# A change to a kernel

A Trainium2 kernel in raw Bass. Each change is traced through the code before it is run; then its result is given, and at the end why.

## The inputs

From the reference program:

~~~python
kernel_name = 'mk_audio_tower_d1_tok_audfeat512_r4_7a1646'
~~~

The reference program's inputs, by name, type and shape:

~~~text
x: float32 [16, 750, 64]
L0_tok_kernel: float32 [9, 64, 128]
L0_tok_bias: float32 [128]
L0_attn_Wqkv: float32 [128, 384]
L0_attn_bqkv: float32 [384]
L0_attn_Wout: float32 [128, 128]
L0_attn_bout: float32 [128]
L0_attn_ln_gamma: float32 [128]
L0_attn_ln_beta: float32 [128]
L0_attn_decay_logits: float32 [8]
L0_ffn_W_router: float32 [128, 32]
L0_ffn_b_router: float32 [32]
L0_ffn_W_up: float32 [8, 128, 341]
L0_ffn_b_up: float32 [8, 341]
L0_ffn_W_down: float32 [32, 341, 128]
L0_ffn_b_down: float32 [32, 128]
~~~

## The kernel

This version passes the check below. Parts that the changes do not touch are left out, as marked.

~~~python
import concourse.bass as bass
from concourse import mybir
from contextlib import ExitStack
def audio_tower_kernel(nc, x, tok_w, tok_b, w_qkv, b_qkv, w_out, b_out, ln_g, ln_b, decay,
                       w_router, b_router, w_up, b_up, w_down, b_down, out):
    f32, bf16, f16 = mybir.dt.float32, mybir.dt.bfloat16, mybir.dt.float16
    i32, u32 = mybir.dt.int32, mybir.dt.uint32
    ALU, ACT, AX = mybir.AluOpType, mybir.ActivationFunctionType, mybir.AxisListType
    NB, L, CIN = x.shape
    TAPS, _, D = tok_w.shape
    LO = L - TAPS + 1
    C = 106
    NC = LO // C
    XC = (L - 1) // NC
    H = decay.shape[0]
    E = D // H
    E1 = E + 1
    N = NB * LO
    NJ = NB * NC
    NE = w_router.shape[1]
    NG = w_up.shape[0]
    GS = NE // NG
    F = w_up.shape[2]
    CAP = N // NE
    FC = 114
    SL = 124
    ROW = D + NE
    SEG = 128 // NE
    JS = NJ // SEG
    HALF = [(0, 4), (4, NC)]
    QH = LO // 2
    LAM = 1.0 / (1.0 + 1e-07)
    EPS_W, EPS_LN, EPS_DEN = 1e-07, 1e-05, 1e-05
    assert NC * C == LO and XC * NC == L - 1 and CAP * NE == N and 3 * FC == F + 1
    ctx = ExitStack()
    with ctx:
        def sb(name, shape, dt=f32):
            return ctx.enter_context(nc.sbuf_tensor(name, shape, dt))
        def pb(name):
            return ctx.enter_context(nc.psum_tensor(name, [128, 512], f32))
        def sem(name):
            return ctx.enter_context(nc.semaphore(name))
        rows = nc.dram_tensor("token_rows", (N, ROW), f32, kind="Internal").ap()
        ident = sb("ident", [128, 128])
        ones = sb("ones", [128, 1])
        zero_w = sb("zero_w", [128, 128])
        wc = sb("wc", [128, (TAPS + 1) // 2, D])
# ... lines 48 to 72 left out
        sq2 = sb("sq2", [128, L - 1])
        sq4 = sb("sq4", [128, LO])
        wnorm = sb("wnorm", [C, 4, NC])
        y = sb("y", [C, NC, D])
        hres = sb("hres", [C, 2, NC, D])
# ... lines 78 to 81 left out
        rs1 = sb("rs1", [C, NC])
        hn = sb("hn", [C, NC, D])
        hnT = sb("hnT", [128, LO])
        tqk = sb("tqk", [128, 2, LO])
        eqk = sb("eqk", [128, 2, LO])
# ... lines 87 to 89 left out
        kd = sb("kd", [128, 2, LO])
        kt = sb("kt", [C, 2, NC, D])
        v1 = sb("v1", [C, 2, NC, H, E1])
        P = sb("P", [C, 2, H, C])
# ... lines 94 to 131 left out
        before = sb("before", [NJ, NJ], bf16)
# ... lines 133 to 148 left out
        act = sb("act", [FC, 2, 3, CAP])
        yw = sb("yw", [SL, 2, 3, D])
        pa = [pb("pa0"), pb("pa1")]
        ps = [pb("ps0"), pb("ps1")]
        po = pb("po")
        pst = pb("pst")
        pc = [pb("pc0"), pb("pc1")]
        p_xg, p_up, p_dn, p_small, p_dcum, p_cum = pa[0], [pa[1], ps[0], ps[1]], po, pst, pc[0], pc[1]
        names = """weights_in consts_pool consts_dve lam_exp lam_done decays_done
            xt_ps xt_sb sq_done wsum_ps wsum_sb wnorm_done scale_step conv_ps tanh_done ybias_done h_done
            stats1  ve1_done rs1_done hn_done hnt_ps hnt_sb qk_ps t_sb e_sb emin_done f_done qd_done qb_done
            kd_done v_ps v_sb kt_ps kt_sb s_ps p0_done p1_raw p1_done o_ps st_ps stm_done state_done den_step o_done
            ot_ps ot_sb wo_ps z_done stats2  ve2_done rs2_done zn_done zg_done hb_done h2_done
            stats3  ve3_done rs3_done hn2_done h2t_ps h2t_sb r_ps lg_done lmax_done lsub_done lexp_done
            lsum_done lrec_done probs_done probs_row
            held_sync held_pool held_act bup_in
            seg_ps seg_act seg_dve bit_step hits_done hits_ps thr_step thr_ps thr_done
            mask_done cnt_ps cnt_sb cex_ps cex_sb dcum_ps dcum_sb reach_done cum_ps inside_done idx_ps wrap_done idx_done
            xgt_ps gcol_done xgt_sb up_ps act_done dn_ps yw_done eps1_done eps2_done eps3_done""".split()
        S = {n: sem(n) for n in names}
        x_in = [sem("x_in0"), sem("x_in1")]
        w_in = [sem("w_in0"), sem("w_in1")]
        x_got = [sem("x_got0"), sem("x_got1")]
        y_out = sem("y_out")
        h2_out = [sem("h2_out0"), sem("h2_out1")]
        row_out = [sem("row_out0"), sem("row_out1")]
        class Batch:
            def __init__(self, m, par):
                self.m, self.par = m, par
            def count(self, per, k, back=0):
                return self.m * (2 * per) + (per * (self.par - back) + k)
            def index(self):
                return self.m * 2 + self.par
        def need(eng, s, value):
            if isinstance(value, int) and value <= 0:
                return
            eng.wait_ge(S[s] if isinstance(s, str) else s, value)
        def chunks(half):
            return range(*HALF[half])
        def hold(eng, s, value):
            if isinstance(value, int) and value <= 0:
                return
            eng.wait_ge(S[s] if isinstance(s, str) else s, value)
            eng.sem_inc(S["held_sync" if eng is nc.sync else "held_pool" if eng is nc.gpsimd else "held_act"])
        ORDER = [("C", "o"), ("S", 0), ("A", "x"), ("C", "w"), ("S", 1), ("V", 0), ("A", "w"), ("C", "z"),
                 ("S", 2), ("V", 1), ("A", "conv0"), ("A", "scale"), ("C", "norm"), ("S", 3), ("V", 2),
                 ("A", "conv1"), ("A", "h0"), ("C", "hn"), ("S", 4), ("V", 3), ("A", "h1"), ("C", "t"),
                 ("S", 5), ("V", 4), ("A", "hn"), ("C", "r"), ("S", 6), ("V", 5), ("A", "hnT"), ("C", "max"),
                 ("V", 6), ("A", "qk"), ("C", "soft"), ("A", "v"), ("A", "kt")]
        PEEL_IN, TAIL = 4, 2
        def run(eng, part):
            def iteration(M, p, a, b, c):
                before = Batch(M, 0) if p else Batch(M - 1, 1)
                batch = {"A": Batch(M, p), "S": before, "V": before, "C": Batch(M - 1, p)}
                for stage, what in ORDER:
                    if {"A": a, "S": b, "V": b, "C": c}[stage]:
                        part(stage, what, batch[stage])
            for i in range(PEEL_IN):
                iteration(i // 2, i % 2, True, i >= 1, i >= 2)
            with eng.Fori(PEEL_IN // 2, NB // 2) as M:
                for p in range(2):
                    iteration(M, p, True, True, True)
            for i in range(NB, NB + TAIL):
                iteration(i // 2, i % 2, False, i < NB + 1, True)
        SEG_BANKS = [pa[0], pa[1], ps[0], ps[1], pc[0], pc[1], po]
        class Expert:
            def __init__(self, m, k):
                self.m, self.k = m + k // 4, k % 4
                self.par = k % 2
            def count(self, per, k, back=0):
                return self.m * (4 * per) + (per * (self.k - back) + k)
            def half(self, back=0):
                return self.m * 2 + (self.k // 2 + 1 - back)
            def index(self):
                return self.m * 4 + self.k
        ORDER2 = [("I", "mask"), ("F", "x"), ("I", "cnt"), ("F", "up"), ("I", "reach"), ("I", "cum"),
                  ("F", "down"), ("I", "idx"), ("F", "out")]
        def run2(eng, part):
            def iteration(M, p, i_on, f_on):
                expert = {"I": Expert(M, p), "F": Expert(M, p - 2) if p >= 2 else Expert(M - 1, p + 2)}
                for stage, what in ORDER2:
                    if {"I": i_on, "F": f_on}[stage]:
                        part(stage, what, expert[stage])
# ... lines 232 to 240 left out
        def _(eng):
# ... lines 242 to 255 left out
            def part(stage, what, b):
                if (stage, what) == ("A", "x"):
                    hold(eng, "xt_ps", b.count(2, 2, back=2))
                    for t in range(2):
                        eng.dma_start(xw[:, b.par, :, t * CIN:(t + 1) * CIN],
                                      x[b.index(), t:t + L - 1, :].rearrange("(c p) d -> p c d", p=XC)
                                      ).then_inc(x_in[b.par], 16)
                if (stage, what) == ("C", "hn"):
                    hold(eng, "h2_done", b.count(2, 2))
                    eng.dma_start(out[b.index(), :, :].rearrange("(c p) d -> p c d", p=C),
                                  h2[:, b.par, :, :]).then_inc(h2_out[b.par], 16)
                if (stage, what) == ("C", "soft"):
                    hold(eng, "hn2_done", b.count(2, 2))
                    hold(eng, "probs_row", b.count(1, 1))
                    eng.dma_start(rows[bass.ds(b.index() * LO, LO), :].rearrange("(c p) d -> p c d", p=C),
                                  row[:, b.par, :, :]).then_inc(row_out[b.par], 16)
            run(eng, part)
            for g in range(NG):
                for k in range(3):
                    n = FC if k < 2 else FC - 1
                    eng.dma_start(bup[0:n, g, k:k + 1], b_up[g, k * FC:k * FC + n].unsqueeze(1)).then_inc(S["bup_in"], 16)
            def part2(stage, what, e):
                if (stage, what) == ("I", "mask"):
                    hold(eng, "up_ps", e.count(3, 3, back=2))
                    hold(eng, "dn_ps", e.count(1, 1, back=2))
                    w = wdn[:, e.par, :, :]
                    n = e.index()
                    eng.dma_start(wup[:, e.par, :], w_up[e.m, :, :]).then_inc(w_in[e.par], 16)
                    eng.dma_start(w[:, 0:2, :], w_down[n, 0:2 * FC, :].rearrange("(k p) d -> p k d", p=FC)
                                  ).then_inc(w_in[e.par], 16)
                    eng.dma_start(w[0:FC - 1, 2, :], w_down[n, 2 * FC:F, :]).then_inc(w_in[e.par], 16)
                    eng.dma_start(w[FC - 1:FC, 2, :], b_down[bass.ds(n, 1), :]).then_inc(w_in[e.par], 16)
# ... lines 288 to 290 left out
        def _(eng):
            made = [0]
            def step(ins):
                made[0] += 1
                ins.then_inc(S["consts_pool"], 1)
                eng.wait_ge(S["consts_pool"], made[0])
            eng.memset(ones[:, :], 1.0).then_inc(S["consts_pool"], 1)
            eng.memset(v1[:, :, :, :, :], 1.0).then_inc(S["consts_pool"], 1)
            eng.memset(expo[:, 0, :], -0.5).then_inc(S["consts_pool"], 1)
# ... lines 300 to 359 left out
            eng.wait_ge(S["decays_done"], 4)
            eng.tensor_scalar(dq[:, :], dq[:, :], float(E) ** -0.5, None, ALU.mult).then_inc(S["decays_done"], 1)
            eng.wait_ge(S["decays_done"], 5)
            def part(stage, what, b):
                if (stage, what) == ("A", "x"):
# ... lines 365 to 370 left out
                    need(eng, "sq_done", b.count(4, 2))
                    eng.tensor_tensor(sq4[:, :], sq2[:, 0:LO], sq2[:, 4:LO + 4], ALU.add).then_inc(S["sq_done"], 1)
                    need(eng, "sq_done", b.count(4, 3))
                    eng.tensor_tensor(sq4[CIN:128, :], sq4[CIN:128, :], sq[CIN:128, TAPS - 2:TAPS - 2 + LO],
                                      ALU.add).then_inc(S["sq_done"], 1)
                    hold(eng, "sq_done", b.count(4, 4))
                if (stage, what) == ("A", "w"):
                    need(eng, "wsum_sb", b.count(1, 1))
                    eng.tensor_tensor(wnorm[:, 1, :], wnorm[:, 0, :], expo[0:C, 1, :], ALU.pow).then_inc(S["wnorm_done"], 1)
                if (stage, what) == ("A", "h1"):
                    need(eng, "ve1_done", b.count(1, 1))
# ... lines 382 to 395 left out
                if (stage, what) == ("C", "z"):
# ... lines 397 to 400 left out
                    eng.tensor_tensor(rs2[:, :], ve2[:, :], expo[0:C, 0, :], ALU.pow).then_inc(S["rs2_done"], 1)
                if (stage, what) == ("C", "norm"):
                    need(eng, "ve3_done", b.count(1, 1))
                    need(eng, "hn2_done", b.count(2, 2, back=1))
# ... lines 405 to 409 left out
            for p in range(2):
                eng.wait_ge(h2_out[p], 16 * NB // 2)
                eng.wait_ge(row_out[p], 16 * NB // 2)
            out_rows = out.rearrange("b t d -> (b t) d")
            def rows_of(t):
                return SL if t < 2 else CAP - 2 * SL
            def part2(stage, what, e):
                if (stage, what) == ("I", "idx"):
# ... lines 418 to 420 left out
                    for t in range(3):
                        n = rows_of(t)
                        eng.indirect_dma_start(
                            out=xg[0:n, e.par, t, :], out_offset=None, in_=rows[:, :],
                            in_offset=bass.IndirectOffsetOnAxis(ap=idx[0:n, e.k, t:t + 1], axis=0)
                        ).then_inc(x_got[e.par], 16)
                if (stage, what) == ("F", "out"):
                    hold(eng, "yw_done", e.count(2, 2))
                    hold(eng, y_out, e.count(48, 0))
                    for t in range(3):
                        n = rows_of(t)
                        eng.indirect_dma_start(
                            out=out_rows, out_offset=bass.IndirectOffsetOnAxis(ap=idx[0:n, e.k, t:t + 1], axis=0),
                            in_=yw[0:n, e.par, t, :], in_offset=None, compute_op=ALU.add).then_inc(y_out, 16)
            run2(eng, part2)
        @block.scalar
        def _(eng):
            eng.wait_ge(S["weights_in"], 16 * N_WEIGHTS)
            eng.wait_ge(S["consts_pool"], N_CONSTS)
            eng.activation(lam[:, :], lam_in[:, :], ACT.Exp, scale=-1.0).then_inc(S["lam_exp"], 1)
            eng.activation(lam_row[:, :], lam_row_in[:, :], ACT.Exp, scale=-1.0).then_inc(S["lam_exp"], 1)
            def part(stage, what, b):
                if (stage, what) == ("A", "x"):
                    for half in range(2):
# ... lines 445 to 447 left out
                        need(eng, "conv_ps", b.count(2, 2, back=1))
                        eng.activation(xT[:, lo * XC:hi * XC], pa[half][:, 0:(hi - lo) * XC],
                                       ACT.Copy).then_inc(S["xt_sb"], 1)
                if (stage, what) in (("A", "h0"), ("A", "h1")):
                    need(eng, "scale_step", b.count(3, 3))
                    for half in [int(what[1])]:
                        need(eng, "conv_ps", b.count(2, half + 1))
                        need(eng, "h_done", b.count(2, half + 1, back=1))
                        for c in chunks(half):
                            k = c - HALF[half][0]
                            eng.activation(y[:, c, :], pa[half][0:C, k * D:(k + 1) * D], ACT.Tanh,
                                           scale=wnorm[:, 3, c:c + 1]).then_inc(S["tanh_done"], 1)
                if (stage, what) == ("A", "hnT"):
                    for half in range(2):
                        lo, hi = HALF[half]
                        need(eng, "hnt_ps", b.count(2, half + 1))
                        need(eng, "v_ps", b.count(2, 2, back=1))
                        eng.activation(hnT[:, lo * C:hi * C], pa[half][:, 0:(hi - lo) * C],
                                       ACT.Copy).then_inc(S["hnt_sb"], 1)
                if (stage, what) == ("A", "qk"):
                    for n in range(4):
                        w, half = n // 2, n % 2
                        need(eng, "qk_ps", b.count(4, n + 1))
                        need(eng, "f_done", b.count(4, n + 1, back=1))
                        cols = slice(half * QH, half * QH + QH)
                        eng.activation(tqk[:, w, cols], pa[half][:, 0:QH], ACT.Identity,
                                       bias=bqk[:, w:w + 1]).then_inc(S["t_sb"], 1)
                        need(eng, "t_sb", b.count(4, n + 1))
                        eng.activation(eqk[:, w, cols], tqk[:, w, cols], ACT.Exp).then_inc(S["e_sb"], 1)
                if (stage, what) == ("A", "kt"):
                    need(eng, "qd_done", b.count(1, 1))
                    need(eng, "s_ps", b.count(14, 14, back=2))
                    for j in range(4):
                        eng.activation(qb[:, b.par, j, :], qd[:, b.par, :], ACT.Copy, scale=head4[:, j:j + 1]
                                       ).then_inc(S["qb_done"], 1)
                if stage == "S":
# ... lines 484 to 495 left out
                if (stage, what) == ("C", "t"):
                    for half in range(2):
# ... lines 498 to 500 left out
                        eng.activation(h2T[:, lo * C:hi * C], pc[half][:, 0:(hi - lo) * C],
                                       ACT.Copy).then_inc(S["h2t_sb"], 1)
                if (stage, what) == ("C", "soft"):
                    need(eng, "lsub_done", b.count(1, 1))
                    eng.activation(lg[:, :, :], lg[:, :, :], ACT.Exp).then_inc(S["lexp_done"], 1)
# ... lines 506 to 511 left out
            def part2(stage, what, e):
                if (stage, what) == ("F", "x"):
                    need(eng, "xgt_ps", e.count(1, 1))
                    need(eng, "up_ps", e.count(3, 3, back=1))
                    eng.activation(xgT[:, :], p_xg[:, 0:CAP], ACT.Copy).then_inc(S["xgt_sb"], 1)
                if (stage, what) == ("F", "up"):
                    need(eng, "dn_ps", e.count(1, 1, back=2))
                    for k in range(3):
                        n = FC if k < 2 else FC - 1
                        hold(eng, "up_ps", e.count(3, k + 1))
                        eng.activation(act[0:n, e.par, k, :], p_up[k][0:n, 0:CAP], ACT.Silu,
                                       bias=bup[0:n, e.m, k:k + 1]).then_inc(S["act_done"], 1)
                if (stage, what) == ("I", "reach"):
                    need(eng, "dcum_ps", e.count(1, 1))
                    need(eng, "cum_ps", e.count(1, 1, back=1))
                    eng.activation(dcum[:, :, :], p_dcum[0:NJ, 0:2 * C].rearrange("p (h t) -> p h t", h=2),
                                   ACT.Copy).then_inc(S["dcum_sb"], 1)
            run2(eng, part2)
        @block.tensor
        def _(eng):
            eng.wait_ge(S["weights_in"], 16 * N_WEIGHTS)
            eng.wait_ge(S["consts_pool"], N_CONSTS)
            def part(stage, what, b):
                if (stage, what) == ("A", "x"):
                    need(eng, x_in[b.par], b.m * 32 + 32)
                    for half in range(2):
                        need(eng, "kt_sb", b.count(2, half + 1, back=1))
                        for c in chunks(half):
                            k = c - HALF[half][0]
                            mm = eng.transpose(pa[half][:, k * XC:(k + 1) * XC], xw[:, b.par, c, :], ident[0:XC, 0:XC])
                        mm.then_inc(S["xt_ps"], 1)
                if (stage, what) == ("A", "w"):
                    need(eng, "sq_done", b.count(4, 4))
                    need(eng, "xt_sb", b.count(2, 1))
                    for c in range(NC):
                        mm = eng.matmul(pa[0][0:C, c:c + 1], sq4[:, c * C:(c + 1) * C], ones[:, :], start=True, stop=True)
                    mm.then_inc(S["wsum_ps"], 1)
                if (stage, what) in (("A", "conv0"), ("A", "conv1")):
                    need(eng, "xt_sb", b.count(2, 2))
                    for half in [int(what[4])]:
                        if half == 0:
                            need(eng, "wsum_sb", b.count(1, 1))
                        for c in chunks(half):
                            k = c - HALF[half][0]
                            dst = pa[half][0:C, k * D:(k + 1) * D]
                            for t in range(4):
                                a = c * C + 2 * t
                                eng.matmul(dst, xT[:, a:a + C], wc[:, t, :], start=(t == 0), stop=False)
                            a = c * C + TAPS - 2
                            mm = eng.matmul(dst, xT[CIN:128, a:a + C], wc[CIN:128, 4, :], start=False, stop=True)
                        mm.then_inc(S["conv_ps"], 1)
                if (stage, what) == ("A", "hnT"):
                    for half in range(2):
                        need(eng, "hn_done", b.count(2, half + 1))
                        need(eng, "tanh_done", b.count(NC, HALF[half][1]))
                        for c in chunks(half):
                            k = c - HALF[half][0]
                            mm = eng.transpose(pa[half][:, k * C:(k + 1) * C], hn[:, c, :], ident[0:C, 0:C])
                        mm.then_inc(S["hnt_ps"], 1)
                if (stage, what) == ("A", "qk"):
                    for n in range(4):
                        w, half = n // 2, n % 2
                        need(eng, "hnt_sb", b.count(2, 2 if half or w else 1))
                        if w:
                            need(eng, "t_sb", b.count(4, half + 1))
                        eng.matmul(pa[half][:, 0:QH], wqkv[:, w * D:(w + 1) * D], hnT[:, half * QH:half * QH + QH],
                                   start=True, stop=True).then_inc(S["qk_ps"], 1)
                if (stage, what) == ("A", "v"):
                    for half in range(2):
                        need(eng, "t_sb", b.count(4, half + 3))
                        for c in chunks(half):
                            k = c - HALF[half][0]
                            mm = eng.matmul(pa[half][0:C, k * D:(k + 1) * D], hnT[:, c * C:(c + 1) * C],
                                            wqkv[:, 2 * D:3 * D], start=True, stop=True)
                        mm.then_inc(S["v_ps"], 1)
                if (stage, what) == ("A", "kt"):
                    need(eng, "f_done", b.count(4, 4))
                    for half in range(2):
                        need(eng, "v_sb", b.count(2, half + 1))
                        for c in chunks(half):
                            k = c - HALF[half][0]
                            mm = eng.transpose(pa[half][0:C, k * D:(k + 1) * D], fqk[:, 1, c * C:(c + 1) * C], ident[:, :])
                        mm.then_inc(S["kt_ps"], 1)
                if stage == "S":
                    c = what
                    tok = slice(c * C, (c + 1) * C)
                    if c == 0:
                        need(eng, "qb_done", b.count(4, 4))
                        need(eng, "kd_done", b.count(1, 1))
                        need(eng, "kt_sb", b.count(2, 2))
                        need(eng, "v_sb", b.count(2, 2))
                    for g in range(2):
                        need(eng, ["p0_done", "p1_raw"][g], b.count(7, c))
                        eng.matmul(ps[g][0:C, 0:4 * C], kd[64 * g:64 * g + 64, b.par, tok],
                                   qb[64 * g:64 * g + 64, b.par, :, tok], start=True, stop=True).then_inc(S["s_ps"], 1)
                    if c < NC - 1:
                        if c == 1:
                            need(eng, "state_done", b.count(6, 1))
                        else:
                            need(eng, "stm_done", b.count(5, c - 1) if c else b.count(5, 5, back=1))
                        eng.matmul(pst[:, 0:H * E1], kt[:, b.par, c, :],
                                   v1[:, b.par, c, :, :].rearrange("p h e -> p (h e)"),
                                   start=True, stop=True).then_inc(S["st_ps"], 1)
                if stage == "V":
                    c = what
                    tok = slice(c * C, (c + 1) * C)
                    need(eng, "o_done", b.count(7, c))
                    if c > 0:
                        need(eng, "state_done", b.count(6, c))
                        eng.matmul(po[0:C, 0:H * E1], qd[:, b.par, tok], state[:, c % 3, :], start=True, stop=False,
                                   skip_group_check=True)
                    for h in range(H):
                        if h % 4 == 0:
                            need(eng, ["p0_done", "p1_done"][h // 4], b.count(7, c + 1))
                        mm = eng.matmul(po[0:C, h * E1:(h + 1) * E1], P[:, c % 2, h, :], v1[:, b.par, c, h, :],
                                        start=(c == 0 and h == 0), stop=(h == H - 1), skip_group_check=True)
                    mm.then_inc(S["o_ps"], 1)
                if (stage, what) == ("C", "o"):
                    for half in range(2):
                        need(eng, "o_done", b.count(7, HALF[half][1]))
                        need(eng, "lg_done", b.count(2, half + 1, back=1))
                        for c in chunks(half):
                            k = c - HALF[half][0]
                            mm = eng.transpose(pc[half][:, k * C:(k + 1) * C], o[:, b.par, c, :], ident[0:C, 0:C])
                        mm.then_inc(S["ot_ps"], 1)
                if (stage, what) == ("C", "w"):
                    for half in range(2):
                        need(eng, "ot_sb", b.count(2, half + 1))
                        for c in chunks(half):
                            k = c - HALF[half][0]
                            mm = eng.matmul(pc[half][0:C, k * D:(k + 1) * D], oT[:, c * C:(c + 1) * C], wo[:, :],
                                            start=True, stop=True)
                        mm.then_inc(S["wo_ps"], 1)
                if (stage, what) == ("C", "t"):
# ... lines 646 to 660 left out
            run(eng, part)
            eng.wait_ge(S["probs_done"], NB)
            for n in range(JS // 4):
                for k in range(4):
# ... lines 665 to 668 left out
            with eng.Fori(0, BITS // 2) as r:
                for k in range(2):
                    need(eng, "hits_done", r * 2 + (k + 1))
                    eng.matmul(pst[:, 0:1], same_expert[:, :], hits[:, :], start=True, stop=True).then_inc(S["hits_ps"], 1)
            eng.wait_ge(S["thr_step"], 1)
            eng.transpose(pst[0:C, 0:NE], thr_wide[:, :], ident[0:NE, 0:NE]).then_inc(S["thr_ps"], 1)
            def part2(stage, what, e):
                if (stage, what) == ("F", "x"):
                    need(eng, x_got[e.par], e.half() * 48)
                    need(eng, "xgt_sb", e.count(1, 1, back=1))
                    for t in range(3):
                        n = SL if t < 2 else CAP - 2 * SL
                        mm = eng.transpose(p_xg[:, t * SL:t * SL + n], xg[0:n, e.par, t, 0:D], ident[0:n, 0:n])
                    mm.then_inc(S["xgt_ps"], 1)
                if (stage, what) == ("F", "up"):
                    need(eng, w_in[e.par], e.half() * 64)
                    need(eng, "xgt_sb", e.count(1, 1))
                    for k in range(3):
                        n = FC if k < 2 else FC - 1
                        need(eng, "act_done", e.count(3, k + 1, back=1))
                        eng.matmul(p_up[k][0:n, 0:CAP], wup[:, e.par, k * FC:k * FC + n], xgT[:, :],
                                   start=True, stop=True).then_inc(S["up_ps"], 1)
                if (stage, what) == ("F", "down"):
                    need(eng, "yw_done", e.count(2, 2, back=1))
                    need(eng, "act_done", e.count(3, 3))
                    for t in range(3):
                        n = SL if t < 2 else CAP - 2 * SL
                        for k in range(3):
                            mm = eng.matmul(p_dn[0:n, t * D:(t + 1) * D], act[:, e.par, k, t * SL:t * SL + n],
# ... lines 698 to 735 left out
            run2(eng, part2)
        @block.vector
        def _(eng):
            eng.wait_ge(S["lam_exp"], 2)
            eng.tensor_scalar(lam[:, :], lam[:, :], 1.0, None, ALU.add).then_inc(S["lam_done"], 1)
            eng.tensor_scalar(lam_row[:, :], lam_row[:, :], 1.0, None, ALU.add).then_inc(S["lam_done"], 1)
            eng.wait_ge(S["lam_done"], 2)
            eng.reciprocal(lam[:, :], lam[:, :]).then_inc(S["lam_done"], 1)
            eng.reciprocal(lam_row[:, :], lam_row[:, :]).then_inc(S["lam_done"], 1)
            eng.wait_ge(S["decays_done"], 5)
            eng.wait_ge(S["weights_in"], 16 * N_WEIGHTS)
            eng.wait_ge(S["consts_pool"], N_CONSTS)
            def norm(b, src, st, mv, ve, tmp, steps_done, ve_done, root_done, last_read):
                need(eng, last_read, b.count(2, 2, back=1))
                need(eng, root_done, b.count(1, 1, back=1))
                base = NC + 5
                for c in range(NC):
                    eng.bn_stats(st[:, c, :], src(c)).then_inc(S[steps_done], 1)
                need(eng, steps_done, b.count(base, NC))
                eng.tensor_tensor(tmp[:, 0, :], st[:, :, 1], st[:, :, 4], ALU.add).then_inc(S[steps_done], 1)
                eng.tensor_tensor(tmp[:, 1, :], st[:, :, 1], st[:, :, 4], ALU.subtract).then_inc(S[steps_done], 1)
                eng.tensor_tensor(tmp[:, 2, :], st[:, :, 2], st[:, :, 5], ALU.add).then_inc(S[steps_done], 1)
                need(eng, steps_done, b.count(base, NC + 3))
                eng.tensor_scalar(mv[:, :], tmp[:, 0, :], 0.5, None, ALU.mult).then_inc(S[steps_done], 1)
                eng.scalar_tensor_tensor(out=tmp[:, 1, :], in0=tmp[:, 1, :], scalar=0.25, in1=tmp[:, 1, :],
                                         op0=ALU.mult, op1=ALU.mult).then_inc(S[steps_done], 1)
                need(eng, steps_done, b.count(base, NC + 5))
                eng.scalar_tensor_tensor(out=ve[:, :], in0=tmp[:, 2, :], scalar=1.0 / D, in1=tmp[:, 1, :],
                                         op0=ALU.mult, op1=ALU.add).then_inc(S[ve_done], 1)
            def part(stage, what, b):
                if (stage, what) == ("A", "w"):
                    need(eng, "wsum_ps", b.count(1, 1))
                    need(eng, "wnorm_done", b.count(1, 1, back=1))
                    eng.tensor_scalar(wnorm[:, 0, :], pa[0][0:C, 0:NC], 0.0, None, ALU.max).then_inc(S["wsum_sb"], 1)
                if (stage, what) == ("A", "scale"):
                    need(eng, "wnorm_done", b.count(1, 1))
                    eng.tensor_scalar(wnorm[:, 2, :], wnorm[:, 1, :], EPS_W, None, ALU.add).then_inc(S["scale_step"], 1)
                    need(eng, "scale_step", b.count(3, 1))
                    eng.reciprocal(wnorm[:, 2, :], wnorm[:, 2, :]).then_inc(S["scale_step"], 1)
                    need(eng, "scale_step", b.count(3, 2))
                    need(eng, "tanh_done", b.count(NC, NC, back=1))
                    eng.tensor_scalar(wnorm[:, 3, :], wnorm[:, 2, :], 1.0, LAM, ALU.min, ALU.mult).then_inc(S["scale_step"], 1)
                if (stage, what) in (("A", "h0"), ("A", "h1")):
                    for half in [int(what[1])]:
                        lo, hi = HALF[half]
                        need(eng, "tanh_done", b.count(NC, hi))
                        eng.tensor_tensor(y[:, lo:hi, :], y[:, lo:hi, :], rowb[0:C, 0:1, :].to_broadcast([C, hi - lo, D]),
                                          ALU.add).then_inc(S["ybias_done"], 1)
                        need(eng, "ybias_done", b.count(2, half + 1))
                        need(eng, "hb_done", b.count(1, 1, back=2))
                        eng.tensor_scalar(hres[:, b.par, lo:hi, :], y[:, lo:hi, :], 0.0, None,
                                          ALU.max).then_inc(S["h_done"], 1)
                if (stage, what) == ("A", "h1"):
                    need(eng, "h_done", b.count(2, 2))
                    norm(b, lambda c: hres[:, b.par, c, :], st1, mv1, ve1, tmp1, "stats1", "ve1_done", "rs1_done", "hn_done")
                if (stage, what) == ("A", "hn"):
                    need(eng, "rs1_done", b.count(1, 1))
                    need(eng, "hnt_ps", b.count(2, 2, back=1))
                    for half in range(2):
                        for c in chunks(half):
                            ins = eng.tensor_scalar(hn[:, c, :], hres[:, b.par, c, :], mv1[:, c:c + 1], rs1[:, c:c + 1],
                                                    ALU.subtract, ALU.mult)
                        ins.then_inc(S["hn_done"], 1)
                if (stage, what) == ("A", "qk"):
                    need(eng, "kt_ps", b.count(2, 2, back=1))
                    need(eng, "kd_done", b.count(1, 1, back=1))
                    for n in range(4):
                        w, half = n // 2, n % 2
                        cols = slice(half * QH, half * QH + QH)
                        need(eng, "e_sb", b.count(4, n + 1))
                        eng.tensor_scalar(eqk[:, w, cols], eqk[:, w, cols], 1.0, None, ALU.min).then_inc(S["emin_done"], 1)
                        need(eng, "emin_done", b.count(4, n + 1))
                        eng.scalar_tensor_tensor(out=fqk[:, w, cols], in0=tqk[:, w, cols], scalar=0.0, in1=eqk[:, w, cols],
                                                 op0=ALU.max, op1=ALU.add).then_inc(S["f_done"], 1)
                        if n == 1:
                            need(eng, "f_done", b.count(4, 2))
# ... lines 812 to 823 left out
                if (stage, what) == ("A", "v"):
                    need(eng, "o_ps", b.count(7, 7, back=2))
                    for half in range(2):
                        lo, hi = HALF[half]
                        need(eng, "v_ps", b.count(2, half + 1))
                        eng.tensor_tensor(v1[:, b.par, lo:hi, :, 0:E],
                                          pa[half][0:C, 0:(hi - lo) * D].rearrange("p (c h e) -> p c h e", h=H, e=E),
                                          rowb[0:C, 1:2, :].to_broadcast([C, hi - lo, D]).rearrange("p c (h e) -> p c h e", h=H),
                                          ALU.add).then_inc(S["v_sb"], 1)
                if (stage, what) == ("A", "kt"):
                    need(eng, "st_ps", b.count(6, 6, back=2))
                    for half in range(2):
                        lo, hi = HALF[half]
                        need(eng, "kt_ps", b.count(2, half + 1))
                        eng.tensor_tensor(kt[:, b.par, lo:hi, :].rearrange("p c (h e) -> p c h e", h=H),
                                          pa[half][0:C, 0:(hi - lo) * D].rearrange("p (c h e) -> p c h e", h=H, e=E),
                                          dks8[0:C, :].unsqueeze(1).unsqueeze(3).to_broadcast([C, hi - lo, H, E]),
                                          ALU.mult).then_inc(S["kt_sb"], 1)
                if stage == "S":
# ... lines 843 to 848 left out
                    if c < NC - 1:
                        need(eng, "st_ps", b.count(6, c + 1))
                        if c == 0:
                            need(eng, "o_ps", b.count(7, 7, back=1))
                            need(eng, "state_done", b.count(6, 6, back=1))
                            eng.tensor_tensor(state[:, 1, :], pst[:, 0:H * E1], blk[:, :], ALU.mult).then_inc(S["state_done"], 1)
                        else:
                            need(eng, "state_done", b.count(6, c))
                            eng.tensor_tensor(state_in[:, :], pst[:, 0:H * E1], blk[:, :], ALU.mult).then_inc(S["stm_done"], 1)
                            need(eng, "stm_done", b.count(5, c))
                            need(eng, "o_ps", b.count(7, c - 1))
                            eng.scalar_tensor_tensor(out=state[:, (c + 1) % 3, :], in0=state[:, c % 3, :], scalar=lamc[:, 0:1],
                                                     in1=state_in[:, :], op0=ALU.mult, op1=ALU.add).then_inc(S["state_done"], 1)
                if stage == "V":
# ... lines 863 to 867 left out
                    need(eng, "o_done", b.count(7, c))
                    eng.tensor_scalar(den[:, 0, :], ov[:, :, E], EPS_DEN, None, ALU.add).then_inc(S["den_step"], 1)
                    need(eng, "den_step", b.count(14, 2 * c + 1))
                    eng.reciprocal(den[:, 1, :], den[:, 0, :]).then_inc(S["den_step"], 1)
# ... lines 872 to 874 left out
                if (stage, what) == ("C", "z"):
# ... lines 876 to 881 left out
                    need(eng, "z_done", b.count(2, 2))
                    norm(b, lambda c: z[:, c, :], st2, mv2, ve2, tmp2, "stats2", "ve2_done", "rs2_done", "zn_done")
                if (stage, what) == ("C", "norm"):
                    need(eng, "rs2_done", b.count(1, 1))
                    for half in range(2):
# ... lines 887 to 903 left out
                    need(eng, "h2_done", b.count(2, 2))
                    norm(b, lambda c: h2[:, b.par, c, :], st3, mv3, ve3, tmp3, "stats3", "ve3_done", "rs3_done", "hn2_done")
                if (stage, what) == ("C", "hn"):
                    need(eng, "rs3_done", b.count(1, 1))
                    need(eng, row_out[b.par], b.m * 16)
                    need(eng, "h2t_ps", b.count(2, 2, back=2))
                    for half in range(2):
# ... lines 911 to 913 left out
                        ins.then_inc(S["hn2_done"], 1)
                if (stage, what) == ("C", "max"):
                    need(eng, "probs_done", b.count(1, 1, back=1))
                    need(eng, "probs_row", b.count(1, 1, back=1))
# ... lines 918 to 922 left out
                    need(eng, "lg_done", b.count(2, 2))
                    eng.tensor_reduce(lmax[:, :], lg[:, :, :], AX.X, ALU.max).then_inc(S["lmax_done"], 1)
                    need(eng, "lmax_done", b.count(1, 1))
                    eng.tensor_tensor(lg[:, :, :], lg[:, :, :], lmax[:, :].unsqueeze(2).to_broadcast([C, NC, NE]),
                                      ALU.subtract).then_inc(S["lsub_done"], 1)
                if (stage, what) == ("C", "soft"):
                    need(eng, "lexp_done", b.count(1, 1))
                    eng.tensor_reduce(lsum[:, 0, :], lg[:, :, :], AX.X, ALU.add).then_inc(S["lsum_done"], 1)
# ... lines 931 to 945 left out
            with eng.Fori(0, BITS // 2) as r:
                for k in range(2):
                    def after(n):
                        return r * (2 * steps_per) + (1 + steps_per * k + n)
# ... lines 950 to 956 left out
                    eng.wait_ge(S["hits_ps"], r * 2 + (k + 1))
                    eng.tensor_scalar(keep[:, :], pst[:, 0:1], float(CAP), -1.0, ALU.is_ge, ALU.mult).then_inc(S["bit_step"], 1)
                    eng.wait_ge(S["bit_step"], after(3))
                    eng.scalar_tensor_tensor(out=thr_bits[:, :], in0=keep[:, :], scalar=bit[:, k:k + 1], in1=thr_bits[:, :],
# ... lines 961 to 963 left out
            eng.wait_ge(S["thr_ps"], 1)
            eng.tensor_copy(thr[:, :], pst[0:C, 0:NE]).then_inc(S["thr_done"], 1)
            eng.wait_ge(S["thr_done"], 1)
            def part2(stage, what, e):
# ... lines 968 to 1017 left out
N_WEIGHTS = 23
BITS = 30
N_CONSTS = 42
_INS = ['x', 'L0_tok_kernel', 'L0_tok_bias', 'L0_attn_Wqkv', 'L0_attn_bqkv', 'L0_attn_Wout', 'L0_attn_bout',
        'L0_attn_ln_gamma', 'L0_attn_ln_beta', 'L0_attn_decay_logits', 'L0_ffn_W_router', 'L0_ffn_b_router',
        'L0_ffn_W_up', 'L0_ffn_b_up', 'L0_ffn_W_down', 'L0_ffn_b_down']
_OUTS = [((16, 742, 128), 'float32')]
def kernel(**inputs):
# ... lines 1026 to 1031 left out
    for name in _INS:
        a = _np.ascontiguousarray(inputs[name])
        arrays[f"in_{name}_dram"] = a
        args.append(nc.dram_tensor(f"in_{name}_dram", a.shape, _mybir.dt.from_np(a.dtype), kind="ExternalInput").ap())
    for i, (shape, dtype) in enumerate(_OUTS):
        dt = _mybir.dt.from_np(_np.dtype(dtype))
        args.append(nc.dram_tensor(f"out_{i}_dram", shape, dt, kind="ExternalOutput").ap())
# ... lines 1039 to 1042 left out
~~~

## The check

Each version is built for the chip and then run in the instruction-level simulator with its race detector on. The run must end, and the outputs must be finite and agree with the reference within bounds. A version can fail by a data race, a semaphore race, a deadlock, NaN or inf, wrong values, a read of memory that it has not written, or a refusal by the build. The simulator fills memory that was never written with NaN and refuses most reads of bytes that still belong to an earlier tile.

## Change 1, to the kernel above

~~~diff
--- before.py
+++ after.py
@@ -179,6 +179,11 @@
                 return self.m * (2 * per) + (per * (self.par - back) + k)
             def index(self):
                 return self.m * 2 + self.par
+        def BEFORE(b):
+            return Batch(b.m, 0) if b.par else Batch(b.m - 1, 1)
+        def AFTER(b):
+            return Batch(b.m + 1, 0) if b.par else Batch(b.m, 1)
+        WSUM_AT = 2
         def need(eng, s, value):
             if isinstance(value, int) and value <= 0:
                 return
@@ -190,11 +195,11 @@
                 return
             eng.wait_ge(S[s] if isinstance(s, str) else s, value)
             eng.sem_inc(S["held_sync" if eng is nc.sync else "held_pool" if eng is nc.gpsimd else "held_act"])
-        ORDER = [("C", "o"), ("S", 0), ("A", "x"), ("C", "w"), ("S", 1), ("V", 0), ("A", "w"), ("C", "z"),
-                 ("S", 2), ("V", 1), ("A", "conv0"), ("A", "scale"), ("C", "norm"), ("S", 3), ("V", 2),
-                 ("A", "conv1"), ("A", "h0"), ("C", "hn"), ("S", 4), ("V", 3), ("A", "h1"), ("C", "t"),
-                 ("S", 5), ("V", 4), ("A", "hn"), ("C", "r"), ("S", 6), ("V", 5), ("A", "hnT"), ("C", "max"),
-                 ("V", 6), ("A", "qk"), ("C", "soft"), ("A", "v"), ("A", "kt")]
+        ORDER = [("C", "o"), ("A", "x"), ("C", "w"), ("S", 0), ("S", 1), ("V", 0), ("C", "z"), ("A", "conv0"),
+                 ("A", "w"), ("S", 2), ("V", 1), ("A", "scale"), ("A", "conv1"), ("S", 3), ("V", 2), ("A", "h0"),
+                 ("A", "h1"), ("S", 4), ("V", 3), ("C", "norm"), ("A", "hn"), ("S", 5), ("V", 4), ("A", "hnT"),
+                 ("C", "hn"), ("S", 6), ("V", 5), ("A", "qk"), ("C", "t"), ("V", 6), ("A", "v"), ("C", "r"),
+                 ("A", "kt"), ("C", "max"), ("C", "soft")]
         PEEL_IN, TAIL = 4, 2
         def run(eng, part):
             def iteration(M, p, a, b, c):
@@ -542,15 +547,13 @@
                         mm.then_inc(S["xt_ps"], 1)
                 if (stage, what) == ("A", "w"):
                     need(eng, "sq_done", b.count(4, 4))
-                    need(eng, "xt_sb", b.count(2, 1))
+                    need(eng, "stm_done", Batch.count(BEFORE(b), 5, WSUM_AT - 1))
                     for c in range(NC):
-                        mm = eng.matmul(pa[0][0:C, c:c + 1], sq4[:, c * C:(c + 1) * C], ones[:, :], start=True, stop=True)
+                        mm = eng.matmul(pst[0:C, c:c + 1], sq4[:, c * C:(c + 1) * C], ones[:, :], start=True, stop=True)
                     mm.then_inc(S["wsum_ps"], 1)
                 if (stage, what) in (("A", "conv0"), ("A", "conv1")):
                     need(eng, "xt_sb", b.count(2, 2))
                     for half in [int(what[4])]:
-                        if half == 0:
-                            need(eng, "wsum_sb", b.count(1, 1))
                         for c in chunks(half):
                             k = c - HALF[half][0]
                             dst = pa[half][0:C, k * D:(k + 1) * D]
@@ -609,6 +612,8 @@
                             need(eng, "state_done", b.count(6, 1))
                         else:
                             need(eng, "stm_done", b.count(5, c - 1) if c else b.count(5, 5, back=1))
+                        if c == WSUM_AT:
+                            need(eng, "wsum_sb", AFTER(b).count(1, 1))
                         eng.matmul(pst[:, 0:H * E1], kt[:, b.par, c, :],
                                    v1[:, b.par, c, :, :].rearrange("p h e -> p (h e)"),
                                    start=True, stop=True).then_inc(S["st_ps"], 1)
@@ -766,7 +771,7 @@
                 if (stage, what) == ("A", "w"):
                     need(eng, "wsum_ps", b.count(1, 1))
                     need(eng, "wnorm_done", b.count(1, 1, back=1))
-                    eng.tensor_scalar(wnorm[:, 0, :], pa[0][0:C, 0:NC], 0.0, None, ALU.max).then_inc(S["wsum_sb"], 1)
+                    eng.tensor_scalar(wnorm[:, 0, :], pst[0:C, 0:NC], 0.0, None, ALU.max).then_inc(S["wsum_sb"], 1)
                 if (stage, what) == ("A", "scale"):
                     need(eng, "wnorm_done", b.count(1, 1))
                     eng.tensor_scalar(wnorm[:, 2, :], wnorm[:, 1, :], EPS_W, None, ALU.add).then_inc(S["scale_step"], 1)
~~~

### Trace

1. The hunks in order.
 - (a) Adds `BEFORE(b)`, `AFTER(b)` (neighbouring Batch objects) and `WSUM_AT = 2`.
 - (b) Replaces `ORDER`, which all engines follow: `("A","x")` moves ahead of `("S",0)`, `("A","w")` after `conv0`, `("C","norm")` after `("A","h1")`, and the router parts go to the end.
 - (c) Tensor `("A","w")`: drops the `xt_sb` wait, adds a `stm_done` wait, and writes `pst[0:C, 0:7]` in place of `pa[0]`.
 - (d) Tensor conv0: drops the `wsum_sb` wait.
 - (e) Tensor stage S, c == 2: adds a `wsum_sb` wait with value `AFTER(b).count(1, 1)`.
 - (f) Vector `("A","w")`: reads `pst[0:C, 0:NC]` in place of `pa[0]`.

2. Constants: `_OUTS` gives NB = 16 and LO = 742, so NC = 742 / 106 = 7. `run` peels i = 0..3, loops M = 2..7 with p = 0, 1 (batches 4 to 15), then runs the tail i = 16, 17. In iteration i, stage A takes batch i, S and V take batch i-1, and C takes batch i-2. The tail calls `iteration(i // 2, i % 2, False, i < NB + 1, True)`, so A is off for both, and S and V are on for i = 16 only.

3. Helper arithmetic. `Batch.count(BEFORE(b), 5, 1)` is a method call with the Batch as `self`, which is legal. For b = Batch(0,0), BEFORE is Batch(-1,1), and count is -10 + 5 + 1 = -4; `need` returns at once. That suits the first iteration, where S is off. For b = Batch(0,1), BEFORE is Batch(0,0), count 1. For b = Batch(2,0), BEFORE is Batch(1,1), count 10 + 5 + 1 = 16: three complete batches give 15, and the first `stm_done` of batch 3 gives 16. Inside the loop, `b.m - 1` and `b.m + 1` are expressions of the same kind as the existing `M - 1`. The values are consistent.

4. Does the weight-sum matmul overwrite state data in `pst` before it is read? In the new order the tensor queue has S0, S1, V0, conv0, A w, S2. S1 wrote `pst[:, 0:H*E1]`. Vector reads it with `tensor_tensor(state_in..., pst...)`, which increments `stm_done`; that is the c = 1 increment, first of five for the batch. The wait added in (c) is for exactly that count. S0's read was covered by `need(eng, "state_done", b.count(6, 1))` before S1. The write is ordered after both reads.

5. Is the Vector read in (f) ordered? It waits `wsum_ps` `b.count(1, 1)`, incremented on the last of seven matmuls. The Trainium skill's tensor engine page says MATMULs complete in program order, so the last increment covers all seven. Each matmul has start and stop set and accumulates nothing, so clearing the bank's written bits over `pst` harms no group. The operand remains one PSUM input at fp32, legal for Vector.

6. Dropped waits. The old `xt_sb` wait protected `pa[0]` from being overwritten while Scalar still copied it; the weight sum no longer touches that bank. conv0 does, but keeps `need(eng, "xt_sb", b.count(2, 2))`. The old `wsum_sb` wait in conv0 protected Vector's read of `pa[0]`, which is gone. `sq4` is rewritten by Pool in the next `("A","x")`; Pool's own `("A","w")` waits `wsum_sb` for the current batch first, and that follows the matmuls. These close.

7. The wait in (e) must keep S2 from overwriting `pst` while Vector reads the sums. First S iteration, i = 1: b = Batch(0,0), AFTER = Batch(0,1), count 0 + 1 + 1 = 2. Vector `("A","w")` has run for batches 0 and 1, giving 2. `("A","w")` precedes `("S",2)` in ORDER on both engines, so it is met. Middle, i = 9: b = Batch(4,0), AFTER = Batch(4,1), count 8 + 1 + 1 = 10; batches 0..9 give 10. Last iteration with A on, i = 15: b = Batch(7,0), AFTER = Batch(7,1), count 14 + 1 + 1 = 16; batches 0..15 give 16. All met.

8. What happens in the tail, i = 16? `before = Batch(8 - 1, 1)`, so S runs with b = Batch(7,1). `AFTER(b)` takes the `b.par` branch and returns Batch(8,0). Its count is 8 * 2 + (1 * 0 + 1) = 17. The value is positive, so `need` emits `wait_ge(wsum_sb, 17)`. The guard is only `if c == WSUM_AT`, inside `c < NC - 1`; c = 2 satisfies both, and nothing tests whether a following batch exists.

9. Who can supply the 17th increment? The printed increment of `wsum_sb` is the `tensor_scalar` in Vector's `("A","w")`, once per batch. With a = False at i = 16, `part` is never called for it. The count settles at 16. The pre-existing Pool wait, `need(eng, "wsum_sb", b.count(1, 1))`, confirms one increment per batch: a hidden extra would make every such count wrong. Tensor therefore stops before the third state matmul of batch 15.

10. Does the stop spread? Vector's S2 waits `st_ps` `b.count(6, 3)`, incremented by the blocked matmul. Later V and C parts of batch 15 wait on `o_ps` and `o_done`; Tensor also never reaches `need(...)` for the router and experts. The kernel cannot end.

11. The reordering itself. Vector `("A","h0")` waits `hb_done` `b.count(1, 1, back=2)`, at i = 2 equal to 2 - 2 + 1 = 1, meaning batch 0, whose C stage also runs at i = 2. `("C","norm")` now comes after `h0`. If `hb_done` were incremented there, Vector would already hang at i = 2; if in Pool's `("C","z")` or in a stage A part, it would be met. The incrementing line is left out, so this stays open, though its bad branch is also a hang.

12. Other moves. Tensor `("C","o")` for batch i-2 needs `o_done` from V in iteration i-1, still earlier. `("A","x")` needs `kt_sb` of the previous batch, from the previous iteration. Sync's `h2_done` and `probs_row` holds concern parts whose Vector lines are partly left out. No printed line shows an unordered access there.

13. Weighing. The new PSUM sharing is ordered in both directions in every iteration where A runs. The certain fault is the S2 wait in the drain iteration: 17 demanded, 16 ever given, on every schedule. The possible `hb_done` hang would be met sooner but leads to the same kind of failure. The forecast is a deadlock.

Verdict before the run: it deadlocks (chance of passing: 3 in 100).

### Result

The version deadlocked.

~~~text
DeadlockException: Deadlock detected!
simulate(): machine quiescent with 9 timeline(s) still parked — deadlock:
  The program has branches, so an instruction said to be still to come may never run.
  Core 0: PE is stuck at I-3603 (Matmult, kernel.py:617): wsum_sb (Sem110) is 16 and must be >= 17. Everything found on this core that adds to it has run; DVE I-5631 (TensorScalarPtr, kernel.py:774) is the last in program order.
  Core 0: PL is stuck at I-820 (EventSemaphore, just before kernel.py:395): p1_raw (Sem137) is 108 and must be >= 109. ACT I-1730 (Activation, kernel.py:492) would add 1, but comes 1 instruction after I-1729, where ACT is stuck; 3 more instructions would add to it.
  Core 0: DVE is stuck at I-5994 (EventSemaphore, just before kernel.py:862): st_ps (Sem140) is 92 and must be >= 93. PE I-3603 (Matmult, kernel.py:617) would add 1, but PE is stuck at it; 3 more instructions would add to it.
  Core 0: ACT is stuck at I-1729 (EventSemaphore, just before kernel.py:492): s_ps (Sem135) is 216 and must be >= 218. PE I-3618 (Matmult, kernel.py:608) would add 1, but comes 11 instructions after I-3603, where PE is stuck; 7 more instructions would add to it.
  Core 0: SP is stuck at I-193 (EventSemaphore, just before kernel.py:270): h2_done (Sem155) is 28 and must be >= 30. DVE I-6053 (TensorTensor, kernel.py:907) would add 1, but comes 38 instructions after I-5994, where DVE is stuck; 3 more instructions would add to it.
~~~

## Trying a fix

Steps 8 and 9 found this: PE I-3603 waits for `wsum_sb` 17 with 16 given. The repair must drop that wait for batch `NB - 1` only, which has no following weight sum; every other batch needs it to protect `pst`. `BEFORE(b)` is never evaluated in the tail.

~~~diff
--- before.py
+++ after.py
@@ -613,5 +613,5 @@
                         else:
                             need(eng, "stm_done", b.count(5, c - 1) if c else b.count(5, 5, back=1))
-                        if c == WSUM_AT:
+                        if c == WSUM_AT and not (isinstance(b.m, int) and b.index() == NB - 1):
                             need(eng, "wsum_sb", AFTER(b).count(1, 1))
                         eng.matmul(pst[:, 0:H * E1], kt[:, b.par, c, :],
~~~

At i = 16 `b.m` is the integer 7 and `b.index()` is 15, so the wait is gone; looped batches keep it. The third state matmul still waits for `stm_done`, and the last sums were read before batch 14's S2. The new risk is a fault in the drain or expert phase that the deadlock hid, since several reordered parts are partly left out. The run had already reached i = 16, which makes that risk small. Chance of passing: 92 in 100.

The patched version passed the check.

The run confirms that the drain wait was the fault and that no other fault stops the patched version in the simulator; it was not run on a chip. The patch cures the fault and gives up neither an overlap nor a part of the change. The same mend could be made in the value: where `AFTER(b).count(1, 1)` is a plain int, cap it at `NB`.

## Why change 1 failed

The rule comes from the code and the message: a wait above the total of all increments never ends. Before the change the sums lay in `pa[0]`, and conv0's own `wsum_sb` wait, for the current batch, kept them until Vector had read them. A chip would hang too (not run); the Trainium skill's page on debugging hangs lists unsatisfiable semaphore waits as a cause.

The trace in hindsight. The forecast of a deadlock was right. Steps 8 and 9 decided it, and step 10's spread also holds. Step 11 rested on left-out lines: the `hb_done` increment is not printed. The result settles that doubt, because the run got past i = 2 to batch 15, and the patched version passes with the same `ORDER`. The ordering of the shared `pst` bank in steps 4, 5 and 7 is supported in the simulator by the patched version; on a chip it is not run.

To carry over. When a software-pipelined loop gains a wait on the next batch's semaphore, evaluate it in the drain iterations, where the stage that increments it is switched off, and compare the value with the total number of increments.
